# A change to a kernel

A Trainium2 kernel in raw Bass. Each change is traced through the code before it is run; then its result is given, and at the end why.

## The inputs

From the reference program:

~~~python
kernel_name = 'mk_xattn_seq_d4_seqx_r4_14c2b4'
~~~

The reference program's inputs, by name, type and shape:

~~~text
x: float32 [8, 256, 512]
ctx_2048: float32 [8, 256, 512]
mask_BxS2_ik0: int32 [8, 256]
L0_xattn_ln1_w: float32 [512]
L0_xattn_ln1_b: float32 [512]
L0_xattn_ln2_w: float32 [512]
L0_xattn_ln2_b: float32 [512]
L0_xattn_maa_x: float32 [512]
L0_xattn_maa_w1: float32 [512, 160]
L0_xattn_maa_w2: float32 [5, 32, 512]
L0_xattn_maa_stack: float32 [1, 5, 512]
L0_xattn_time_decay: float32 [512]
L0_xattn_td_w1: float32 [512, 64]
L0_xattn_td_w2: float32 [64, 512]
L0_xattn_u: float32 [32, 16, 1]
L0_xattn_Wr: float32 [512, 512]
L0_xattn_Wk: float32 [512, 512]
L0_xattn_Wv: float32 [512, 512]
L0_xattn_Wg: float32 [512, 512]
L0_xattn_Wo: float32 [512, 512]
L0_xattn_gn_w: float32 [512]
L0_xattn_gn_b: float32 [512]
L0_xattn_ffn_maa_k: float32 [512]
L0_xattn_ffn_maa_r: float32 [512]
L0_xattn_Wfk: float32 [512, 512]
L0_xattn_Wfr: float32 [512, 512]
L0_xattn_Wfv: float32 [512, 512]
L1_xattn_q_w: float32 [512, 512]
L1_xattn_q_b: float32 [512]
L1_xattn_kv_w: float32 [512, 1024]
L1_xattn_kv_b: float32 [1024]
L1_xattn_out_w: float32 [512, 512]
L1_xattn_out_b: float32 [512]
L1_xattn_postnorm_w: float32 [512]
L1_xattn_mlp_w1: float32 [512, 2048]
L1_xattn_mlp_b1: float32 [2048]
L1_xattn_mlp_w2: float32 [2048, 512]
L1_xattn_mlp_b2: float32 [512]
L2_xattn_ln1_w: float32 [512]
L2_xattn_ln1_b: float32 [512]
L2_xattn_ln2_w: float32 [512]
L2_xattn_ln2_b: float32 [512]
L2_xattn_maa_x: float32 [512]
L2_xattn_maa_w1: float32 [512, 160]
L2_xattn_maa_w2: float32 [5, 32, 512]
L2_xattn_maa_stack: float32 [5, 512]
L2_xattn_time_decay: float32 [512]
L2_xattn_decay_w1: float32 [512, 64]
L2_xattn_decay_w2: float32 [64, 512]
L2_xattn_faaaa: float32 [32, 16]
L2_xattn_Wr: float32 [512, 512]
L2_xattn_Wk: float32 [512, 512]
L2_xattn_Wv: float32 [512, 512]
L2_xattn_Wg: float32 [512, 512]
L2_xattn_Wo: float32 [512, 512]
L2_xattn_gn_w: float32 [512]
L2_xattn_gn_b: float32 [512]
L2_xattn_ffn_maa_k: float32 [512]
L2_xattn_ffn_maa_r: float32 [512]
L2_xattn_ffn_Wk: float32 [512, 512]
L2_xattn_ffn_Wr: float32 [512, 512]
L2_xattn_ffn_Wv: float32 [512, 512]
L3_xattn_w_q: float32 [512, 512]
L3_xattn_w_k: float32 [512, 512]
L3_xattn_w_v: float32 [512, 512]
L3_xattn_w_o: float32 [512, 512]
L3_xattn_alpha: float32 []
~~~

## The kernel

This version passes the check below. Parts that the changes do not touch are left out, as marked.

~~~python
import numpy as np
from contextlib import ExitStack
import concourse.bass as bass
from concourse import mybir
F32 = mybir.dt.float32
F32R = mybir.dt.float32r
I32 = mybir.dt.int32
ALU = mybir.AluOpType
ACT = mybir.ActivationFunctionType
AX = mybir.AxisListType.X
P = 128
E = 512
NC = E // P
B = 8
T = 256
TT = T // P
S = 16
# ... lines 18 to 36 left out
def up_to(n, per, k):
    return n * per + k
# ... lines 39 to 41 left out
def wait_apart(eng, s, sem, value):
    eng.wait_ge(sem, value)
    eng.nop().then_inc(s["parted"], 1)
def in_step(t, j):
    return 0 <= (t - 1 if j in IN_C else t + 2 if j in IN_F else t + 1) < B
class Step:
    def __init__(self, layer, t, u=None):
        tt = t if u is None else u * 2 + t
        self.first_t, self.t, self.parity = t, tt, t % 2
        self.wkv, self.behind = 0 <= t < B, in_step(t, C_OT)
        self.ahead, self.first = in_step(t, A_XK), in_step(t, F_XT)
        self.nb, self.nc = tt + B * layer, tt + (B * layer - 1)
        self.na, self.nf = tt + (B * layer + 1), tt + (B * layer + 2)
        self.steps = tt + (2 + (B + 3) * layer)
        made = [sum(in_step(i, j) for i in range(-2, t) for j in range(p, NJ, 2)) + B * layer * NJ // 2
                for p in range(2)]
        self.fills = [m if u is None else u * NJ + m for m in made]
        self.jobs = sum(made) if u is None else u * (2 * NJ) + sum(made)
    def job(self, j):
        return self.jobs + sum(in_step(self.first_t, i) for i in range(j + 1))
    def fills_before(self, j):
        return self.fills[j % 2] + sum(in_step(self.first_t, i) for i in range(j % 2, j, 2))
# ... lines 64 to 73 left out
def rwkv_layer(nc, layer, k, sems, w, x_src, x_dst):
    ident, stT, s0, selr, red, head8 = k["ident"], k["stT"], k["s0"], k["selr"], k["red"], k["head8"]
    tag = f"r{layer}_"
    with ExitStack() as ctx:
        def sb(name, shape, dt=F32):
            return ctx.enter_context(nc.sbuf_tensor(tag + name, shape, dt))
        wr, wk, wv, wg, wo = (sb(n, [P, NC, E]) for n in ("wr", "wk", "wv", "wg", "wo"))
# ... lines 81 to 88 left out
        kT = [sb(f"kT{i}", [P, NC, T]) for i in range(2)]
# ... lines 90 to 119 left out
        D, V, O = k["D"], k["V"], k["O"]
        dcm = [d[:, :, :].rearrange("p b (c t) -> p (b c) t", t=T) for d in D]
        s = sems
        xs = x_src.rearrange("b (s p) e -> b p s e", p=P)
# ... lines 124 to 129 left out
        with nc.Block() as block:
            @block.sync
            def _(sp):
# ... lines 133 to 141 left out
                def body(st):
                    if st.behind:
                        sp.dma_start(tm(xr), xs[st.t - 1]).then_inc(s["x_residual"], 16)
                    if st.first:
                        if st.ahead:
                            wait_apart(sp, s, s["dense"], st.job(A_CF))
                        sp.dma_start(tm(a0), xs[st.t + 2]).then_inc(s["x_loaded"], 16)
                        wait_apart(sp, s, s["x_loaded"], up_to(st.nf, 16, 16))
                    if st.behind:
                        wait_apart(sp, s, s["x_new"], up_to(st.nc, 1, 1))
                        sp.dma_start(xd[st.t - 1], tm(xr)).then_inc(s["x_stored"], 16)
                        sp.wait_ge(s["x_stored"], up_to(st.nc, 16, 16))
                    step_end(sp, st)
                pipeline(sp, layer, body)
            @block.tensor
            def _(pe):
                pe.wait_ge(s["weights"], up_to(layer, 16 * 14, 16 * 14))
                pe.wait_ge(s["zeros"], up_to(layer, 7, 7))
                def free(st, j):
                    wait(pe, s[f"free{j % 2}"], st.fills_before(j))
                    return job_of(st, j)
# ... lines 163 to 268 left out
                def body(st):
                    if st.wkv:
                        spread_v(st, 0)
                    for g in range(NG):
                        if st.wkv and g >= 1:
                            spread_v(st, g)
                        for j in SLOTS[g]:
                            if in_step(st.first_t, j):
                                dense(st, j)
                        if st.wkv and g >= 1:
                            reduce_heads(st, g - 1)
                    if st.wkv:
                        reduce_heads(st, NG - 1)
                        pe.wait_ge(s["reduced"], up_to(st.nb, NG, NG))
                    pe.wait_ge(s["dense"], st.job(NJ - 1))
                    step_end(pe, st)
                pipeline(pe, layer, body)
            @block.scalar
            def _(act):
                act.wait_ge(s["weights"], up_to(layer, 16 * 14, 16 * 14))
                act.wait_ge(s["zeros"], up_to(layer, 7, 7))
                def dense(st, j):
                    dt_, dc = job_of(st, j)
                    q = st.parity
                    def made():
                        act.wait_ge(s["dense"], st.job(j))
# ... lines 295 to 299 left out
                    elif j == C_GNT:
                        made()
                        for c in range(NC):
                            m = act.activation(cm(c0)[:, c, :], dc[:, c, :], ACT.Identity,
                                               bias=par[:, GNB, c:c + 1], scale=par[:, GNW, c:c + 1])
                        m.then_inc(fr, 1)
                    elif j in (C_XT, F_XT):
                        dst, lw, lb, row, batch = ((ext2, LN2W, LN2B, 0, st.t - 1) if j == C_XT
# ... lines 308 to 311 left out
                        for c in range(NC):
                            m = act.activation(dst[:, c, 1:T + 1], dc[:, c, :], ACT.Identity,
                                               bias=par[:, lb, c:c + 1], scale=par[:, lw, c:c + 1])
# ... lines 315 to 377 left out
                def body(st):
                    for g in range(NG):
                        if st.wkv:
                            wkv(st, g)
                            if g % 4 == 1 and g >= 4:
                                read_o(st, g // 4 - 1)
                        for j in SLOTS[g]:
                            if in_step(st.first_t, j):
                                dense(st, j)
                    if st.wkv:
                        read_o(st, NC - 1)
                        act.wait_ge(s["o_read"], up_to(st.nb, NC, NC))
                    if st.first:
                        act.wait_ge(s["tanh1"], up_to(st.nf, 5, 5))
                    if st.ahead:
                        act.wait_ge(s["v_high"], up_to(st.na, 1, 1))
                    if st.behind:
                        act.wait_ge(s["kk"], up_to(st.nc, 1, 1))
                    step_end(act, st)
                pipeline(act, layer, body)
            @block.gpsimd
            def _(pool):
# ... lines 400 to 437 left out
                def body(st):
                    for g in range(NG):
                        if st.wkv:
                            wkv(st, g)
                        if st.first and C_FK in SLOTS[g]:
                            _, mv, vare, rstd = norms["1"]
                            wait_apart(pool, s, s["moments1"], up_to(st.nf, 2, 2))
                            inverse_root(s["rstd1"], mv[:, :, 1], vare, rstd, st.nf, 1.0)
                        for j in SLOTS[g]:
                            if in_step(st.first_t, j):
                                dense(st, j)
                        if st.behind and g == 1:
                            scale_heads(st)
                    if st.wkv:
                        pool.wait_ge(s["rs_pool"], up_to(st.nb, len(ON_POOL), len(ON_POOL)))
                    if st.ahead:
                        pool.wait_ge(s["v_low"], up_to(st.na, 1, 1))
                        pool.wait_ge(s["mixed"], up_to(st.na, 5, 5))
                    if st.behind:
                        pool.wait_ge(s["rstd2"], up_to(st.nc, 2, 2))
                    if st.first:
                        pool.wait_ge(s["rstd1"], up_to(st.nf, 2, 2))
                    step_end(pool, st)
                pipeline(pool, layer, body)
            @block.vector
            def _(dve):
# ... lines 464 to 497 left out
                def dense(st, j):
                    dt_, dc = job_of(st, j)
                    q = st.parity
                    def made():
                        dve.wait_ge(s["dense"], st.job(j))
# ... lines 503 to 505 left out
                    if j == C_OT:
# ... lines 507 to 515 left out
                        dve.tensor_reduce(hsum, o, AX, ALU.add).then_inc(s["hsum"], 1)
# ... lines 517 to 521 left out
                    elif j == C_GNT:
                        read(j)
                        dve.scalar_tensor_tensor(out=cm(c0), in0=cm(c0), scalar=0.5, in1=gT[1 - q][:, :, :],
                                                 op0=ALU.mult, op1=ALU.mult).then_inc(s["gated"], 1)
                    elif j == C_WO:
                        made()
                        dve.wait_ge(s["x_residual"], up_to(st.nc, 16, 16))
                        dve.tensor_tensor(tm(xr), tm(xr), dt_[:, :, :], ALU.add).then_inc(fr, 1)
# ... lines 530 to 540 left out
                    elif j == C_FV:
                        made()
                        read(C_FR)
                        dve.scalar_tensor_tensor(out=tm(c0), in0=tm(c0), scalar=1.0, in1=dt_[:, :, :],
                                                 op0=ALU.add, op1=ALU.mult).then_inc(fr, 1)
                        read(j)
                        dve.scalar_tensor_tensor(out=xr[:, :], in0=c0[:, :], scalar=0.5, in1=xr[:, :],
                                                 op0=ALU.mult, op1=ALU.add).then_inc(s["x_new"], 1)
# ... lines 549 to 553 left out
                    elif j in MIXES:
# ... lines 555 to 558 left out
                        for c in range(NC):
                            m = dve.scalar_tensor_tensor(out=cm((m0, m1)[turn % 2])[:, c, :], in0=dc[:, c, :],
                                                         scalar=par[:, MAAK + f, c:c + 1], in1=cm(sx)[:, c, :],
                                                         op0=ALU.add, op1=ALU.mult).then_inc(s["shift_mixed"], 1)
                        dve.wait_ge(s["shift_mixed"], up_to(st.na, 20, 4 * turn + 4))
                        dve.nop().then_inc(fr, 1)
                    elif j == A_PG:
                        dve.wait_ge(s["g_tanh"], up_to(st.na, 1, 1))
                        dve.scalar_tensor_tensor(out=gT[1 - q][:, :, :], in0=cm(a0), scalar=1.0, in1=dc,
                                                 op0=ALU.add, op1=ALU.mult).then_inc(fr, 1)
# ... lines 569 to 571 left out
                        for c in range(NC):
                            dve.scalar_tensor_tensor(out=cm(a0)[:, c, :], in0=rT[1 - q][:, c, :],
                                                     scalar=par[:, BONUS, c:c + 1], in1=kT[1 - q][:, c, :],
                                                     op0=ALU.mult, op1=ALU.mult).then_inc(s["ruk"], 1)
# ... lines 576 to 578 left out
                    elif j == A_VT:
                        made()
                        read(A_CF)
                        dve.tensor_tensor(uv[1 - q][:, :, :].rearrange("p s (h j) -> p (s h) j", j=S),
                                          dt_[:, :, :].rearrange("p s (h j) -> p (s h) j", j=S),
                                          coef.unsqueeze(2).broadcast_to([P, TT * NC * HT, S]), ALU.mult).then_inc(fr, 1)
                def wkv(st, g):
# ... lines 586 to 589 left out
                    for half in range(2):
                        dve.wait_ge(s["spread"], up_to(st.nb, 2 * NG, 2 * g + half + 1))
                        dve.tensor_tensor(drive[:, 2 * half:2 * half + 2, 1:T],
                                          V[half][:, :].rearrange("p (i t) -> p i t", i=2)[:, :, 0:T - 1], k_,
                                          ALU.mult).then_inc(s["kv"], 1)
# ... lines 595 to 599 left out
                    dve.tensor_tensor_scan(state[g % 2][:, :, :].rearrange("p j t -> p (j t)"),
                                           wrep[:, :, :].rearrange("p j t -> p (j t)"),
                                           drive[:, :, :].rearrange("p j t -> p (j t)"),
                                           0.0, ALU.mult, ALU.add).then_inc(s["scanned"], 1)
                    if g not in ON_POOL:
                        dve.wait_ge(s["scanned"], up_to(st.nb, NG, g + 1))
                        dve.tensor_tensor(state[g % 2][:, :, :], state[g % 2][:, :, :],
                                          rT[st.parity][:, c:c + 1, :].broadcast_to([P, 4, T]),
                                          ALU.mult).then_inc(s["rs"], 1)
                def body(st):
                    for g in range(NG):
                        if st.wkv:
                            wkv(st, g)
                        if st.behind and g == 1:
# ... lines 614 to 617 left out
                            dve.tensor_scalar(hve, hvar, 1.0 / S, EPS, ALU.mult, ALU.add).then_inc(s["hve"], 1)
# ... lines 619 to 632 left out
                    if st.ahead:
                        dve.wait_ge(s[f"free{A_VT % 2}"], st.read(A_VT))
# ... lines 635 to 645 left out
NH = 16
DH = 32
KEYS = 2 * T
# ... lines 649 to 654 left out
L_Q, L_KX, L_VX, L_P = 0, 1, 2, 3
# ... lines 656 to 659 left out
L_NEXT = (L_CT, L_KC, L_KC2, L_VC, L_VC2, L_XT)
# ... lines 661 to 664 left out
def latent_jobs(n, j, buffers):
    before = sum(i % 2 in buffers for i in L_NEXT) if not isinstance(n, int) or n >= 0 else 0
    per = NJ_L // 2 * len(buffers)
    own = sum(in_latent(n, i) for i in range(j) if i % 2 in buffers)
    return (n * per if not isinstance(n, int) or n >= 0 else 0) + (before + own)
def latent_layer(nc, k, s, w, ctx_dram, mask, x_src, x_dst):
    ident, nhalf = k["ident"], k["nhalf"]
    with ExitStack() as ctx:
        def sb(name, shape, dt=F32):
            return ctx.enter_context(nc.sbuf_tensor("l_" + name, shape, dt))
        wq, wk, wv, wo = (sb(n, [P, NC, E]) for n in ("wq", "wk", "wv", "wo"))
# ... lines 676 to 681 left out
        ctok = sb("ctok", [P, TT, E])
        xtok = sb("xtok", [P, TT, E])
# ... lines 684 to 688 left out
        kT = sb("kT", [P, NC, KEYS])
        v = sb("v", [P, KT, E])
        probs = [[sb(f"probs{i}{j}", [P, KEYS]) for j in range(TT)] for i in range(2)]
        ring = sb("ring", [P, 8, KT, T])
        small = sb("small", [P, 80])
        top = small[:, 0:2 * TT]
        neg = small[:, 4:4 + 2 * TT]
        squares, meane, rstd = (small[:, o:o + TT] for o in (8, 10, 12))
        total = small[:, 16:16 + TT * NH]
        inv = small[:, 48:48 + TT * NH]
        invT = probs[0][0][0:NH, 0:T]
        D, V, O = k["D"], k["V"], k["O"]
        dcm = [d[:, :, :].rearrange("p b (c t) -> p (b c) t", t=T) for d in D]
        hidden = ring[:, 0:4, :, :].rearrange("p a c t -> p (a c) t")
        cT, xT = hT[:, :, 0:T], hT[:, :, T:KEYS]
# ... lines 704 to 708 left out
        cs = ctx_dram.rearrange("b (s p) e -> b p s e", p=P)
        xs = x_src.rearrange("b (s p) e -> b p s e", p=P)
        xd = x_dst.rearrange("b (s p) e -> b p s e", p=P)
        def made_value(n, j):
            return latent_jobs(n, j, (0, 1)) + 1
        def fills_before(n, j):
            return latent_jobs(n, j, (j % 2,))
        def batches(eng, body):
            body(-1)
            with eng.Fori(0, B - 1) as n:
                body(n)
            body(B - 1)
        def batch_end(eng, n):
            eng.nop().then_inc(s["l_batch_done"], 1)
            wait_apart(eng, s, s["l_batch_done"], up_to(n, 5, 5))
        with nc.Block() as block:
            @block.sync
            def _(sp):
                for dst, name in ((wk, "wk"), (wv, "wv"), (wq, "wq")):
                    sp.dma_start(dst[:, :, :], w[name].rearrange("(c p) n -> p c n", p=P)).then_inc(s["l_weights"], 16)
                sp.dma_start(par[:, :], w["par"]).then_inc(s["l_weights"], 16)
                sp.dma_start(out_b[:, :], w["out_b"].partition_broadcast(P)).then_inc(s["l_weights"], 16)
                sp.dma_start(b2[:, :], w["b2"].partition_broadcast(P)).then_inc(s["l_weights"], 16)
                sp.dma_start(ctok[:, :, :], cs[0]).then_inc(s["l_ctx"], 16)
                sp.dma_start(xtok[:, :, :], xs[0]).then_inc(s["l_x"], 16)
                sp.dma_start(maski, mask[0].partition_broadcast(P)).then_inc(s["l_mask"], 16)
                sp.dma_start(wo[:, :, :], w["wo"].rearrange("(c p) n -> p c n", p=P)).then_inc(s["l_late_weights"], 16)
                sp.dma_start(expand[:, :], w["expand"]).then_inc(s["l_late_weights"], 16)
                for dst, name in ((w1, "w1"), (w2, "w2")):
                    sp.dma_start(dst[:, :, :], w[name].rearrange("(c p) n -> p c n", p=P)).then_inc(s["l_late_weights"], 16)
                def batch(n):
                    if in_latent(n, L_CT):
                        wait_apart(sp, s, s["l_dense"], latent_jobs(n, L_Q, (0, 1)))
                        wait_apart(sp, s, s["l_ctx"], up_to(n, 16, 16))
                        sp.dma_start(ctok[:, :, :], cs[n + 1]).then_inc(s["l_ctx"], 16)
                        wait_apart(sp, s, s["l_masked"], up_to(n, TT * NH, TT * NH))
                        wait_apart(sp, s, s["l_mask"], up_to(n, 16, 16))
                        sp.dma_start(maski, mask[n + 1].partition_broadcast(P)).then_inc(s["l_mask"], 16)
                        wait_apart(sp, s, s["l_biased"], up_to(n, 1, 1))
                        wait_apart(sp, s, s["l_x"], up_to(n, 16, 16))
                        sp.dma_start(xtok[:, :, :], xs[n + 1]).then_inc(s["l_x"], 16)
                    batch_end(sp, n)
                    wait_apart(sp, s, s["l_new"], up_to(n, 1, 1))
                    sp.dma_start(xd[n], xnew[:, :, :]).then_inc(s["l_stored"], 16)
# ... lines 753 to 755 left out
                sp.wait_ge(s["l_stored"], up_to(B - 1, 16, 16))
            @block.tensor
            def _(pe):
                pe.wait_ge(s["l_weights"], 16 * 6)
                pe.wait_ge(s["l_zeros"], 2)
                def batch(n):
                    def free(j):
                        wait(pe, s[f"l_free{j % 2}"], fills_before(n, j))
                        return D[j % 2], dcm[j % 2]
                    def evacuated(j):
                        pe.wait_ge(s[f"l_free{j % 2}"], fills_before(n, j) + 1)
                    def done(m):
                        m.then_inc(s["l_dense"], 1)
# ... lines 769 to 817 left out
                    this, more = in_latent(n, L_Q), in_latent(n, L_CT)
# ... lines 819 to 872 left out
                    if this:
# ... lines 874 to 881 left out
                        pe.wait_ge(s["l_dense"], made_value(n, L_M2))
# ... lines 883 to 887 left out
            def _(act):
                act.wait_ge(s["l_weights"], 16 * 6)
                def batch(n):
                    def made(j):
                        act.wait_ge(s["l_dense"], made_value(n, j))
                        return D[j % 2], dcm[j % 2]
                    def done(m, j):
                        m.then_inc(s[f"l_free{j % 2}"], 1)
# ... lines 896 to 899 left out
                    def exps(h):
                        act.wait_ge(s["l_neg"], up_to(n, NH, h + 1))
                        for tt in range(TT):
                            p_ = probs[h % 2][tt]
                            act.activation(p_[:, :], p_[:, :], ACT.Exp, bias=neg[:, TT * (h % 2) + tt:TT * (h % 2) + tt + 1],
                                           scale=1.0 / DH, accum_out=total[:, tt * NH + h:tt * NH + h + 1])\
# ... lines 906 to 911 left out
                    def read_o(c):
                        act.wait_ge(s["l_values"], up_to(n, NC, c + 1))
                        act.activation(aT[:, c, :], O[c % 2][:, 0:T], ACT.Copy).then_inc(s["l_o_read"], 1)
                    this, more = in_latent(n, L_Q), in_latent(n, L_CT)
# ... lines 916 to 945 left out
                    if this:
                        act.wait_ge(s["l_residual"], up_to(n, 1, 1))
                        for tt in range(TT):
                            act.activation(scratch[:, tt, :], attended[:, tt, :], ACT.Square,
                                           accum_out=squares[:, tt:tt + 1]).then_inc(s["l_squares"], 1)
# ... lines 951 to 954 left out
                    if this:
# ... lines 956 to 959 left out
                        for part in range(4):
                            _, dc = made(L_H + part)
                            for i in range(4):
                                o = 4 * part + i
                                m = act.activation(hidden[:, o, :], dc[:, i, :], ACT.Gelu_apprx_tanh,
                                                   bias=par[:, B1 + o:B1 + o + 1])
                            done(m, L_H + part)
                        act.wait_ge(s[f"l_free{(L_H + 3) % 2}"], fills_before(n, L_H + 3) + 1)
# ... lines 968 to 970 left out
            def _(pool):
# ... lines 972 to 974 left out
                def batch(n, first):
                    if not first:
                        wait_apart(pool, s, s["l_stored"], up_to(n - 1, 16, 16))
                    pool.wait_ge(s["l_x"], up_to(n, 16, 16))
                    for tt in range(TT):
                        pool.tensor_tensor(xnew[:, tt, :], xtok[:, tt, :], b2[:, :], ALU.add).then_inc(s["l_xnew"], 1)
                    pool.wait_ge(s["l_values"], up_to(n, NC, NC))
                    for tt in range(TT):
                        pool.tensor_tensor(xb[:, tt, :], xtok[:, tt, :], out_b[:, :], ALU.add).then_inc(s["l_xb"], 1)
                    pool.wait_ge(s["l_xnew"], up_to(n, TT, TT))
                    pool.wait_ge(s["l_xb"], up_to(n, TT, TT))
                    pool.nop().then_inc(s["l_biased"], 1)
                    wait_apart(pool, s, s["l_squares"], up_to(n, 2, 2))
                    pool.tensor_scalar(meane, squares, 1.0 / E, RMS_EPS, ALU.mult, ALU.add).then_inc(s["l_rstd"], 1)
                    pool.wait_ge(s["l_rstd"], up_to(n, 2, 1))
                    pool.tensor_tensor(rstd, meane, nhalf[:, :], ALU.pow).then_inc(s["l_rstd"], 1)
                    pool.wait_ge(s["l_rstd"], up_to(n, 2, 2))
                    batch_end(pool, n)
                batch(0, True)
                with pool.Fori(1, B) as n:
                    batch(n, False)
            @block.vector
            def _(dve):
                dve.wait_ge(s["l_weights"], 16 * 6)
                dve.wait_ge(s["l_zeros"], 2)
                def batch(n):
                    def made(j):
                        dve.wait_ge(s["l_dense"], made_value(n, j))
                        return D[j % 2], dcm[j % 2]
                    def done(m, j):
                        m.then_inc(s[f"l_free{j % 2}"], 1)
                    def mask_and_max(h):
                        if h >= 2:
                            dve.wait_ge(s["l_dense"], made_value(n, L_P + h - 2))
                        for tt in range(TT):
                            wait_apart(dve, s, s["l_scores"], up_to(n, TT * NH, TT * h + tt + 1))
                            dve.tensor_tensor_reduce(probs[h % 2][tt][:, :], V[tt][:, :], maskb[:, :], 1.0, MASKED,
                                                     ALU.add, ALU.max, top[:, TT * (h % 2) + tt:TT * (h % 2) + tt + 1])\
# ... lines 1013 to 1015 left out
                        dve.tensor_scalar(neg[:, at], top[:, at], -1.0 / DH, None, ALU.mult).then_inc(s["l_neg"], 1)
# ... lines 1017 to 1021 left out
                    this, more = in_latent(n, L_Q), in_latent(n, L_CT)
                    if this:
                        dve.wait_ge(s["l_mask"], up_to(n, 16, 16))
                        dve.tensor_scalar(maskb[:, 0:T], maski, 0.0, MASKED, ALU.is_equal, ALU.mult)\
                           .then_inc(s["l_bias"], 1)
                        _, dc = made(L_Q)
                        for hh in range(4):
                            r = slice(DH * hh, DH * hh + DH)
                            m = dve.tensor_tensor(qz[r, :, hh, :], dc[r, :, :],
                                                  par[r, QB:QB + NC].unsqueeze(2).broadcast_to([DH, NC, T]), ALU.add)
                        done(m, L_Q)
                        dve.wait_ge(s["l_bias"], up_to(n, 1, 1))
                        for h in range(NH + 2):
                            if h < NH:
                                mask_and_max(h)
                            if 1 <= h <= NH and (h - 1) % 2 == 1:
                                evacuate(h - 1)
                        dve.wait_ge(s["l_exp"], up_to(n, TT * NH, TT * NH))
                        dve.reciprocal(inv, total).then_inc(s["l_inv"], 1)
                        _, dc = made(L_RB)
                        dve.wait_ge(s["l_o_read"], up_to(n, NC, NC))
                        m = dve.tensor_tensor(aT[:, :, :], aT[:, :, :], dc, ALU.mult)
                        done(m, L_RB)
                        dve.wait_ge(s[f"l_free{L_RB % 2}"], fills_before(n, L_RB) + 1)
                        dve.nop().then_inc(s["l_scaled"], 1)
                        dt_, _ = made(L_OUT)
                        dve.wait_ge(s["l_biased"], up_to(n, 1, 1))
                        done(dve.tensor_tensor(attended, xb[:, :, :], dt_[:, :, :], ALU.add), L_OUT)
                        dve.wait_ge(s[f"l_free{L_OUT % 2}"], fills_before(n, L_OUT) + 1)
                        dve.nop().then_inc(s["l_residual"], 1)
                        dve.wait_ge(s["l_rstd"], up_to(n, 2, 2))
                        for tt in range(TT):
                            dve.tensor_scalar(xn[:, tt, :], attended[:, tt, :], rstd[:, tt:tt + 1], None, ALU.mult)\
                               .then_inc(s["l_normed"], 1)
                    if more:
                        _, dc = made(L_XT)
                        done(dve.tensor_copy(xT, dc), L_XT)
                    if this:
                        dt_, _ = made(L_M2)
                        done(dve.tensor_tensor(xnew[:, :, :], xnew[:, :, :], dt_[:, :, :], ALU.add), L_M2)
                        dve.wait_ge(s[f"l_free{L_M2 % 2}"], fills_before(n, L_M2) + 1)
# ... lines 1063 to 1119 stand in the diff
                        for r in range(2):
                            o = 2 * half + r
                            for c in range(NC):
                                m = pe.matmul(D[half][:, r, :], a[:, c, o * P:(o + 1) * P], b_[:, c, :],
                                              start=(c == 0), stop=(c == NC - 1))
# ... lines 1125 to 1183 stand in the diff
                    for half in range(2):
# ... lines 1185 to 1243 stand in the diff
v_low g_tanh ruk""".split()
# ... lines 1245 to 1251 stand in the diff
        def sb(name, shape, dt=F32):
            return ctx.enter_context(nc.sbuf_tensor(name, shape, dt))
        s = {n: ctx.enter_context(nc.semaphore("s_" + n)) for n in ["constants", "rounded", "parted"] + RWKV_SEMS + LATENT_SEMS + CROSS_SEMS}
        k = dict(
            ident=sb("ident", [P, P]), stT=sb("stT", [P, B, 2, NC]), s0=sb("s0", [P, B, NC, S]),
            selr=sb("selr", [P, S, P], F32R), red=sb("red", [P, 4, 32]), head8=sb("head8", [P, HT]),
            nhalf=sb("nhalf", [P, TT]),
            D=[ctx.enter_context(nc.psum_tensor(f"D{i}", [P, 2, 512], F32)) for i in range(2)],
            V=[ctx.enter_context(nc.psum_tensor(f"V{i}", [P, 512], F32)) for i in range(2)],
            O=[ctx.enter_context(nc.psum_tensor(f"O{i}", [P, 512], F32)) for i in range(2)],
        )
        with nc.sbuf_tensor("sel", [P, S, P], F32) as sel, nc.Block() as block:
            @block.sync
            def _(sp):
                for dst, name in ((k["ident"], "c_ident"), (sel, "c_sel"), (k["red"], "c_red"), (k["head8"], "c_head8"),
                                  (k["stT"], "state_rows"), (k["s0"], "state_heads")):
                    sp.dma_start(dst[tuple([slice(None)] * len(dst.shape))], t[name]).then_inc(s["constants"], 16)
                sp.wait_ge(s["constants"], 16 * 6)
            @block.vector
            def _(dve):
                dve.memset(k["nhalf"][:, :], -0.5).then_inc(s["rounded"], 1)
                dve.wait_ge(s["constants"], 16 * 6)
                dve.tensor_copy(k["selr"][:, :, :], sel[:, :, :]).then_inc(s["rounded"], 1)
                dve.wait_ge(s["rounded"], 2)
        def rw(i):
            return {n: t[f"r{i}_{n}"] for n in ("w1", "w2", "td1", "td2", "Wk", "Wv", "Wr", "Wg", "Wo", "Wfr", "Wfk", "Wfv", "par")}
        rwkv_layer(nc, 0, k, s, rw(0), t["x"], scratch[0])
        latent_layer(nc, k, s, {n: t["l_" + n] for n in ("wq", "wk", "wv", "wo", "w1", "w2", "par", "expand", "out_b", "b2")},
                     t["ctx"], t["mask"], scratch[0], scratch[1])
        rwkv_layer(nc, 1, k, s, rw(1), scratch[1], scratch[2])
        cross_layer(nc, k, s, {n: t["x_" + n] for n in ("wq", "wk", "wv", "wo", "alpha")}, t["ctx"], scratch[2], out)
def laid_out(inputs):
    a = {n: np.asarray(x) for n, x in inputs.items()}
# ... lines 1285 to 1294 left out
    t = {
        "x": a["x"], "ctx": ctx, "mask": a["mask_BxS2_ik0"].reshape(B, 1, T),
        "c_ident": np.eye(P, dtype=np.float32), "c_sel": sel, "c_red": red,
        "c_head8": (head[:, None] == np.arange(HT)[None, :]).astype(np.float32),
        "state_rows": ctx[:, 0:2].reshape(B, 2, NC, P).transpose(3, 0, 1, 2),
        "state_heads": ctx[:, 2:2 + S].reshape(B, NC, P, S).transpose(2, 0, 1, 3),
    }
    for i, pre, names in ((0, "L0_xattn_", ("td_w1", "td_w2", "u", "Wfk", "Wfr", "Wfv")),
# ... lines 1303 to 1305 left out
        stack = g("maa_stack").reshape(5, E)
        vectors = [g("ln1_w"), g("ln1_b"), g("maa_x"), *stack, g("time_decay"), u.reshape(E), g("gn_w"), g("gn_b"),
                   g("ln2_w"), g("ln2_b"), g("ffn_maa_k"), g("ffn_maa_r")]
        t |= {f"r{i}_w1": g("maa_w1"), f"r{i}_w2": g("maa_w2").reshape(5 * DM, E), f"r{i}_td1": td1, f"r{i}_td2": td2,
# ... lines 1310 to 1313 left out
    kvw, kvb = g("kv_w").reshape(E, E, 2), g("kv_b").reshape(E, 2)
    t |= {"l_wq": g("q_w"), "l_wk": kvw[:, :, 0], "l_wv": kvw[:, :, 1], "l_wo": g("out_w"), "l_w1": g("mlp_w1"),
          "l_w2": g("mlp_w2"),
          "l_par": np.concatenate([cols(v) for v in (g("q_b"), kvb[:, 0], kvb[:, 1], g("postnorm_w"), g("mlp_b1"))], axis=1),
          "l_expand": (np.arange(NH)[:, None] == np.arange(E)[None, :] // DH).astype(np.float32),
          "l_out_b": g("out_b").reshape(1, E), "l_b2": g("mlp_b2").reshape(1, E)}
    g = lambda n: a["L3_xattn_" + n]
    t |= {"x_wq": g("w_q"), "x_wk": g("w_k"), "x_wv": g("w_v"), "x_wo": g("w_o").T, "x_alpha": g("alpha").reshape(1, 1)}
    return {n: np.ascontiguousarray(x) for n, x in t.items()}
def kernel(**inputs):
# ... lines 1324 to 1327 left out
    t = {n[3:]: nc.dram_tensor(n, x.shape, mybir.dt.from_np(x.dtype), kind="ExternalInput").ap()
# ... lines 1329 to 1333 left out
~~~

## The check

Each version is built for the chip and then run in the instruction-level simulator with its race detector on. The run must end, and the outputs must be finite and agree with the reference within bounds. A version can fail by a data race, a semaphore race, a deadlock, NaN or inf, wrong values, a read of memory that it has not written, or a refusal by the build. The simulator fills memory that was never written with NaN and refuses most reads of bytes that still belong to an earlier tile.

## Change 1, to the kernel above

~~~diff
--- before.py
+++ after.py
@@ -1063,57 +1063,82 @@
                         dve.nop().then_inc(s["l_new"], 1)
                         batch_end(dve, n)
                 batches(dve, batch)
-X_CT, X_XT, X_K, X_V, X_S, X_PT, X_O = range(7)
+X_S, X_CT, X_XT, X_PT, X_K, X_O, X_V = range(7)
+X_NEXT = (X_CT, X_XT, X_K, X_V)
+X_IN_D = ((X_CT, X_K, X_V), (X_XT, X_O))
+class CrossBatch:
+    def __init__(self, n, u=None):
+        self.n, self.parity = (n if u is None else u * 2 + n), n % 2
+        self.this, self.more = n >= 0, n + 1 < B or u is not None
+    def has(self, j):
+        return self.more if j in X_NEXT else self.this
+    def before(self, j, kinds, first):
+        own = sum(self.has(i) for i in kinds if i < j)
+        if not self.this:
+            return first + own
+        return self.n * len(kinds) + (first + sum(i in X_NEXT for i in kinds) + own)
+    def made(self, j):
+        return self.before(j, range(7), 4) + 1
+    def buffer(self, j):
+        return 0 if j in X_IN_D[0] else 1
+    def fills_before(self, j):
+        return self.before(j, X_IN_D[self.buffer(j)], 2)
 def cross_layer(nc, k, s, w, ctx_dram, x_src, out):
     ident = k["ident"]
     scale = float(E) ** -0.5
     with ExitStack() as ctx:
         def sb(name, shape, dt=F32):
             return ctx.enter_context(nc.sbuf_tensor("x_" + name, shape, dt))
+        def pair(name, shape):
+            return [sb(f"{name}{i}", shape) for i in range(2)]
         wq, wk, wv, wo = (sb(n, [P, NC, E]) for n in ("wq", "wk", "wv", "wo"))
         wkq = sb("wkq", [P, NC, E])
         wvo = sb("wvo", [P, NC, E])
         alpha = sb("alpha", [P, 1])
-        ctok = sb("ctok", [P, TT, E])
-        xtok = sb("xtok", [P, TT, E])
-        cT = sb("cT", [P, NC, T])
-        xT = sb("xT", [P, NC, T])
-        kT = sb("kT", [P, NC, T])
-        v = sb("v", [P, TT, E])
+        ctok, xtok = pair("ctok", [P, TT, E]), pair("xtok", [P, TT, E])
+        cT, xT, kT = pair("cT", [P, NC, T]), pair("xT", [P, NC, T]), pair("kT", [P, NC, T])
+        v, y = pair("v", [P, TT, E]), pair("y", [P, TT, E])
         probs = sb("probs", [P, TT, T])
         pT = sb("pT", [P, TT, T])
-        y = sb("y", [P, TT, E])
         small = sb("small", [P, 32])
         top, neg, total, inv, gain = (small[:, 4 * i:4 * i + TT] for i in range(5))
-        D = k["D"]
+        D, S_, PT_ = k["D"], k["V"], k["O"]
         dcm = [d[:, :, :].rearrange("p b (c t) -> p (b c) t", t=T) for d in D]
         cs = ctx_dram.rearrange("b (s p) e -> b p s e", p=P)
         xs = x_src.rearrange("b (s p) e -> b p s e", p=P)
         yd = out.rearrange("b (s p) e -> b p s e", p=P)
-        def made_value(n, j):
-            return up_to(n, 7, j + 1 + 4)
-        def fills_before(n, j):
-            return up_to(n, 4 - j % 2, j // 2 + 2)
-        def batch_end(eng, n):
+        def batch_end(eng, b):
             eng.nop().then_inc(s["x_batch_done"], 1)
-            wait_apart(eng, s, s["x_batch_done"], up_to(n, 4, 4))
+            wait_apart(eng, s, s["x_batch_done"], up_to(b.n, 4, 4))
+        def batches(eng, body):
+            body(CrossBatch(-1))
+            body(CrossBatch(0))
+            with eng.Fori(0, (B - 2) // 2) as u:
+                body(CrossBatch(1, u))
+                body(CrossBatch(2, u))
+            body(CrossBatch(B - 1))
         with nc.Block() as block:
             @block.sync
             def _(sp):
-                for dst, name in ((wq, "wq"), (wk, "wk"), (wv, "wv"), (wo, "wo")):
-                    sp.dma_start(dst[:, :, :], w[name].rearrange("(c p) n -> p c n", p=P)).then_inc(s["x_weights"], 16)
-                sp.dma_start(alpha[:, :], w["alpha"].partition_broadcast(P)).then_inc(s["x_weights"], 16)
-                with sp.Fori(0, B) as n:
-                    sp.dma_start(ctok[:, :, :], cs[n]).then_inc(s["x_ctx"], 16)
-                    sp.dma_start(xtok[:, :, :], xs[n]).then_inc(s["x_x"], 16)
-                    wait_apart(sp, s, s["x_y"], up_to(n, 2, 2))
-                    sp.dma_start(yd[n], y[:, :, :]).then_inc(s["x_out"], 16)
-                    sp.wait_ge(s["x_out"], up_to(n, 16, 16))
-                    batch_end(sp, n)
+                for dst, name, sem in ((wk, "wk", "x_weights"), (wq, "wq", "x_weights"),
+                                       (wv, "wv", "x_weights_v"), (wo, "wo", "x_weights_v")):
+                    sp.dma_start(dst[:, :, :], w[name].rearrange("(c p) n -> p c n", p=P)).then_inc(s[sem], 16)
+                sp.dma_start(alpha[:, :], w["alpha"].partition_broadcast(P)).then_inc(s["x_weights_v"], 16)
+                def batch(b):
+                    if b.more:
+                        sp.dma_start(ctok[1 - b.parity][:, :, :], cs[b.n + 1]).then_inc(s["x_ctx"], 16)
+                        sp.dma_start(xtok[1 - b.parity][:, :, :], xs[b.n + 1]).then_inc(s["x_x"], 16)
+                    if b.this:
+                        if not isinstance(b.n, int) or b.n >= 1:
+                            wait_apart(sp, s, s["x_out"], up_to(b.n, 16, 0))
+                        batch_end(sp, b)
+                        sp.dma_start(yd[b.n], y[b.parity][:, :, :]).then_inc(s["x_out"], 16)
+                batches(sp, batch)
+                sp.wait_ge(s["x_out"], up_to(B - 1, 16, 16))
             @block.tensor
             def _(pe):
-                pe.wait_ge(s["x_weights"], 16 * 5)
-                for i, (a, b_) in enumerate(((wk, wq), (wv, wo))):
+                for i, (a, b_, sem, n) in enumerate(((wk, wq, "x_weights", 2), (wv, wo, "x_weights_v", 3))):
+                    pe.wait_ge(s[sem], 16 * n)
                     for half in range(2):
                         if i:
                             pe.wait_ge(s[f"x_free{half}"], i)
@@ -1125,59 +1150,67 @@
                         m.then_inc(s["x_dense"], 1)
                 pe.wait_ge(s["x_free0"], 2)
                 pe.wait_ge(s["x_free1"], 2)
-                def batch(n):
+                def batch(b):
                     def free(j):
-                        pe.wait_ge(s[f"x_free{j % 2}"], fills_before(n, j))
-                        return D[j % 2], dcm[j % 2]
+                        i = b.buffer(j)
+                        pe.wait_ge(s[f"x_free{i}"], b.fills_before(j))
+                        return D[i], dcm[i]
                     def evacuated(j):
-                        pe.wait_ge(s[f"x_free{j % 2}"], fills_before(n, j) + 1)
+                        pe.wait_ge(s[f"x_free{b.buffer(j)}"], b.fills_before(j) + 1)
                     def done(m):
                         m.then_inc(s["x_dense"], 1)
-                    for j, src, loaded in ((X_CT, ctok, "x_ctx"), (X_XT, xtok, "x_x")):
-                        pe.wait_ge(s[loaded], up_to(n, 16, 16))
-                        _, dc = free(j)
-                        for c in range(NC):
+                    here, there = b.parity, 1 - b.parity
+                    if b.this:
+                        for tt in range(TT):
+                            for c in range(NC):
+                                m = pe.matmul(S_[tt][:, 0:T], xT[here][:, c, tt * P:(tt + 1) * P], kT[here][:, c, :],
+                                              start=(c == 0), stop=(c == NC - 1))
+                        done(m)
+                    if b.more:
+                        for j, src, loaded in ((X_CT, ctok[there], "x_ctx"), (X_XT, xtok[there], "x_x")):
+                            pe.wait_ge(s[loaded], up_to(b.n, 16, 32))
+                            _, dc = free(j)
+                            for c in range(NC):
+                                for tt in range(TT):
+                                    m = pe.transpose(dc[:, c, tt * P:(tt + 1) * P], src[:, tt, c * P:(c + 1) * P],
+                                                     ident[:, :])
+                            done(m)
+                    if b.this:
+                        pe.wait_ge(s["x_exp"], up_to(b.n, TT, TT))
+                        for kt in range(TT):
                             for tt in range(TT):
-                                m = pe.transpose(dc[:, c, tt * P:(tt + 1) * P], src[:, tt, c * P:(c + 1) * P],
+                                m = pe.transpose(PT_[kt][:, tt * P:(tt + 1) * P], probs[:, tt, kt * P:(kt + 1) * P],
                                                  ident[:, :])
                         done(m)
-                    _, dc = free(X_K)
-                    for o in range(NC):
-                        for c in range(NC):
-                            m = pe.matmul(dc[:, o, :], wkq[:, c, o * P:(o + 1) * P], cT[:, c, :],
-                                          start=(c == 0), stop=(c == NC - 1))
-                    done(m)
-                    dt_, _ = free(X_V)
-                    for tt in range(TT):
-                        for c in range(NC):
-                            m = pe.matmul(dt_[:, tt, :], cT[:, c, tt * P:(tt + 1) * P], wvo[:, c, :],
-                                          start=(c == 0), stop=(c == NC - 1))
-                    done(m)
-                    evacuated(X_K)
-                    dt_, _ = free(X_S)
-                    for tt in range(TT):
-                        for c in range(NC):
-                            m = pe.matmul(dt_[:, tt, 0:T], xT[:, c, tt * P:(tt + 1) * P], kT[:, c, :],
-                                          start=(c == 0), stop=(c == NC - 1))
-                    done(m)
-                    evacuated(X_S)
-                    _, dc = free(X_PT)
-                    for kt in range(TT):
-                        for tt in range(TT):
-                            m = pe.transpose(dc[:, kt, tt * P:(tt + 1) * P], probs[:, tt, kt * P:(kt + 1) * P],
-                                             ident[:, :])
-                    done(m)
-                    evacuated(X_PT)
-                    dt_, _ = free(X_O)
-                    for tt in range(TT):
-                        for kt in range(TT):
-                            m = pe.matmul(dt_[:, tt, :], pT[:, kt, tt * P:(tt + 1) * P], v[:, kt, :],
-                                          start=(kt == 0), stop=(kt == TT - 1))
-                    done(m)
-                with pe.Fori(0, B) as n:
-                    batch(n)
-                    pe.wait_ge(s["x_dense"], made_value(n, X_O))
-                    batch_end(pe, n)
+                    if b.more:
+                        evacuated(X_CT)
+                        evacuated(X_XT)
+                        _, dc = free(X_K)
+                        for o in range(NC):
+                            for c in range(NC):
+                                m = pe.matmul(dc[:, o, :], wkq[:, c, o * P:(o + 1) * P], cT[there][:, c, :],
+                                              start=(c == 0), stop=(c == NC - 1))
+                        done(m)
+                    if b.this:
+                        pe.wait_ge(s["x_pt_read"], up_to(b.n, TT, TT))
+                        dt_, _ = free(X_O)
+                        for tt in range(TT):
+                            for kt in range(TT):
+                                m = pe.matmul(dt_[:, tt, :], pT[:, kt, tt * P:(tt + 1) * P], v[here][:, kt, :],
+                                              start=(kt == 0), stop=(kt == TT - 1))
+                        done(m)
+                    if b.more:
+                        evacuated(X_K)
+                        dt_, _ = free(X_V)
+                        for tt in range(TT):
+                            for c in range(NC):
+                                m = pe.matmul(dt_[:, tt, :], cT[there][:, c, tt * P:(tt + 1) * P], wvo[:, c, :],
+                                              start=(c == 0), stop=(c == NC - 1))
+                        done(m)
+                        evacuated(X_V)
+                    if b.this:
+                        batch_end(pe, b)
+                batches(pe, batch)
             @block.scalar
             def _(act):
                 for i, dst in enumerate((wkq, wvo)):
@@ -1185,59 +1218,62 @@
                         act.wait_ge(s["x_dense"], 2 * i + half + 1)
                         act.activation(dst[:, 2 * half:2 * half + 2, :], D[half][:, :, :], ACT.Copy)\
                            .then_inc(s[f"x_free{half}"], 1)
-                def batch(n):
-                    def made(j):
-                        act.wait_ge(s["x_dense"], made_value(n, j))
-                        return D[j % 2], dcm[j % 2]
-                    def done(m, j):
-                        m.then_inc(s[f"x_free{j % 2}"], 1)
-                    _, dc = made(X_CT)
-                    done(act.activation(cT[:, :, :], dc, ACT.Copy), X_CT)
-                    _, dc = made(X_XT)
-                    done(act.activation(xT[:, :, :], dc, ACT.Copy), X_XT)
-                    _, dc = made(X_K)
-                    done(act.activation(kT[:, :, :], dc, ACT.Copy), X_K)
-                    act.wait_ge(s["x_neg"], up_to(n, 1, 1))
-                    dt_, _ = D[X_S % 2], None
-                    for tt in range(TT):
-                        m = act.activation(probs[:, tt, :], dt_[:, tt, 0:T], ACT.Exp, bias=neg[:, tt:tt + 1],
-                                           scale=scale, accum_out=total[:, tt:tt + 1])
-                    done(m, X_S)
-                    _, dc = made(X_PT)
-                    done(act.activation(pT[:, :, :], dc[:, 0:TT, :], ACT.Copy), X_PT)
-                with act.Fori(0, B) as n:
-                    batch(n)
-                    act.wait_ge(s["x_free1"], fills_before(n, X_PT) + 1)
-                    batch_end(act, n)
+                def batch(b):
+                    def copy(j, dst):
+                        i = b.buffer(j)
+                        act.wait_ge(s["x_dense"], b.made(j))
+                        act.activation(dst[:, :, :], dcm[i], ACT.Copy).then_inc(s[f"x_free{i}"], 1)
+                    if b.this:
+                        act.wait_ge(s["x_neg"], up_to(b.n, 1, 1))
+                        for tt in range(TT):
+                            act.activation(probs[:, tt, :], S_[tt][:, 0:T], ACT.Exp, bias=neg[:, tt:tt + 1],
+                                           scale=scale, accum_out=total[:, tt:tt + 1]).then_inc(s["x_exp"], 1)
+                    if b.more:
+                        copy(X_XT, xT[1 - b.parity])
+                    if b.this:
+                        act.wait_ge(s["x_dense"], b.made(X_PT))
+                        for kt in range(TT):
+                            act.activation(pT[:, kt, :], PT_[kt][:, 0:T], ACT.Copy).then_inc(s["x_pt_read"], 1)
+                    if b.more:
+                        copy(X_K, kT[1 - b.parity])
+                    if b.this:
+                        batch_end(act, b)
+                batches(act, batch)
             @block.vector
             def _(dve):
-                dve.wait_ge(s["x_weights"], 16 * 5)
-                def batch(n):
+                dve.wait_ge(s["x_weights_v"], 16 * 3)
+                def batch(b):
                     def made(j):
-                        dve.wait_ge(s["x_dense"], made_value(n, j))
-                        return D[j % 2], dcm[j % 2]
-                    dt_, _ = made(X_V)
-                    dve.tensor_copy(v[:, :, :], dt_[:, :, :]).then_inc(s["x_free1"], 1)
-                    dt_, _ = made(X_S)
-                    dve.tensor_reduce(top, dt_[:, :, 0:T], AX, ALU.max).then_inc(s["x_top"], 1)
-                    dve.wait_ge(s["x_top"], up_to(n, 1, 1))
-                    dve.tensor_scalar(neg, top, -scale, None, ALU.mult).then_inc(s["x_neg"], 1)
-                    dve.wait_ge(s["x_free0"], fills_before(n, X_S) + 1)
-                    dve.reciprocal(inv, total).then_inc(s["x_inv"], 1)
-                    dve.wait_ge(s["x_inv"], up_to(n, 1, 1))
-                    dve.tensor_scalar(gain, inv, alpha[:, 0:1], None, ALU.mult).then_inc(s["x_gain"], 1)
-                    dve.wait_ge(s["x_gain"], up_to(n, 1, 1))
-                    dve.wait_ge(s["x_x"], up_to(n, 16, 16))
-                    dt_, _ = made(X_O)
-                    for tt in range(TT):
-                        m = dve.scalar_tensor_tensor(out=y[:, tt, :], in0=dt_[:, tt, :], scalar=gain[:, tt:tt + 1],
-                                                     in1=xtok[:, tt, :], op0=ALU.mult, op1=ALU.add)
-                        m.then_inc(s["x_y"], 1)
-                    dve.wait_ge(s["x_y"], up_to(n, 2, 2))
-                    dve.nop().then_inc(s["x_free0"], 1)
-                with dve.Fori(0, B) as n:
-                    batch(n)
-                    batch_end(dve, n)
+                        dve.wait_ge(s["x_dense"], b.made(j))
+                    if b.this:
+                        made(X_S)
+                        for tt in range(TT):
+                            dve.tensor_reduce(top[:, tt:tt + 1], S_[tt][:, 0:T], AX, ALU.max).then_inc(s["x_top"], 1)
+                        dve.wait_ge(s["x_top"], up_to(b.n, TT, TT))
+                        dve.tensor_scalar(neg, top, -scale, None, ALU.mult).then_inc(s["x_neg"], 1)
+                    if b.more:
+                        made(X_CT)
+                        dve.tensor_copy(cT[1 - b.parity][:, :, :], dcm[0]).then_inc(s["x_free0"], 1)
+                    if b.this:
+                        dve.wait_ge(s["x_exp"], up_to(b.n, TT, TT))
+                        dve.reciprocal(inv, total).then_inc(s["x_inv"], 1)
+                        dve.wait_ge(s["x_inv"], up_to(b.n, 1, 1))
+                        dve.tensor_scalar(gain, inv, alpha[:, 0:1], None, ALU.mult).then_inc(s["x_gain"], 1)
+                        dve.wait_ge(s["x_gain"], up_to(b.n, 1, 1))
+                        dve.wait_ge(s["x_x"], up_to(b.n, 16, 16))
+                        made(X_O)
+                        for tt in range(TT):
+                            dve.scalar_tensor_tensor(out=y[b.parity][:, tt, :], in0=D[1][:, tt, :],
+                                                     scalar=gain[:, tt:tt + 1], in1=xtok[b.parity][:, tt, :],
+                                                     op0=ALU.mult, op1=ALU.add).then_inc(s["x_y"], 1)
+                        dve.wait_ge(s["x_y"], up_to(b.n, TT, TT))
+                        dve.nop().then_inc(s["x_free1"], 1)
+                    if b.more:
+                        made(X_V)
+                        dve.tensor_copy(v[1 - b.parity][:, :, :], D[0][:, :, :]).then_inc(s["x_free0"], 1)
+                    if b.this:
+                        batch_end(dve, b)
+                batches(dve, batch)
 RWKV_SEMS = """weights zeros step_done dense free0 free1 spread kv s0_in wrep scanned rs rs_pool reduced o_read
 x_residual x_new x_stored x_loaded centred squared hsum hvar hve hrs gn_scaled gated stats1 moments1 rstd1 normed1
 stats2 moments2 rstd2 normed2 shifted1 shifted2 mix0 mix2 kk tanh1 shift_mixed mixed tanh_d decay v v_high
@@ -1245,7 +1281,8 @@
 LATENT_SEMS = """l_batch_done l_weights l_late_weights l_xb l_xnew l_zeros l_ctx l_x l_mask l_bias l_dense l_free0 l_free1 l_scores l_masked
 l_neg l_exp l_values l_o_read l_inv l_scaled l_attended l_residual l_squares l_biased l_rstd l_normed l_new
 l_stored""".split()
-CROSS_SEMS = """x_batch_done x_weights x_ctx x_x x_dense x_free0 x_free1 x_top x_neg x_inv x_gain x_y x_out""".split()
+CROSS_SEMS = """x_batch_done x_weights x_weights_v x_ctx x_x x_dense x_free0 x_free1 x_exp x_pt_read x_top x_neg
+x_inv x_gain x_y x_out""".split()
 def four_layers(nc, t, out):
     scratch = [nc.dram_tensor(f"x_after_{i}", [B, T, E], F32, kind="Internal").ap() for i in range(3)]
     with ExitStack() as ctx:
~~~

### Trace

1. The hunks in order.
 - Job numbers become S=0, CT=1, XT=2, PT=3, K=4, O=5, V=6. `CrossBatch` computes the `x_dense` and `x_free0/1` values.
 - `ctok`, `xtok`, `cT`, `xT`, `kT`, `v`, `y` become pairs. Scores move to `k["V"]` and probability transposes to `k["O"]`.
 - `batches` runs -1, 0, a loop over 1..6, then 7.
 - SP: weights split over `x_weights` and `x_weights_v`; loads go one batch ahead; stores come after `batch_end`.
 - PE: order S, CT, XT, PT, K, O, V, waiting on `x_exp` and `x_pt_read`.
 - ACT: exps, XT copy, pT copies, K copy. DVE: maxima, CT copy, gain, y, V copy.
 - `CROSS_SEMS` gains `x_weights_v`, `x_exp`, `x_pt_read`.

2. `x_dense` counts. The weight products add 4. Batch -1 has `this` false, so made(CT)=5, XT=6, K=7, V=8. Batch 0 adds `first`=4 plus four X_NEXT jobs: S=9, CT=10, XT=11, PT=12, K=13, O=14, V=15. Batch 3 starts at 21+8+1=30 for S, which is 8+3·7+1. Batch 7 has only S, PT, O: 58, 59, 60. PE issues in numeric order, so every value fits.

3. Buffer fills. D[0] carries CT, K, V: 2, 3, 4 in batch -1, then 5, 6, 7 in batch 0. D[1] carries XT, O: XT=2 in batch -1, then 3 and 4; batch 1 starts at 2+3=5; batch 7 has O at 14+3=17 with no XT. The increments are the DVE copy (CT), the ACT copy (K), the DVE copy (V) on `x_free0`, and the ACT copy (XT), the DVE nop (O) on `x_free1`. Each refill waits for the previous release, so the two incrementing engines alternate. The preamble gives 1 and 2 on each, from ACT only. These counts hold.

4. Can scores in V[0..1] be overwritten while read? PE issues S of batch n+1 after it waited in batch n on `x_exp` ≥ 2n+2. The exps waited on `x_neg`, which follows both reductions. The PT banks are rewritten only after PE waited on `x_pt_read` in the previous batch. Two D tensors at two banks each, plus two V and two O, make eight banks. Each `S_[tt]` and `PT_[kt]` is a bank of its own, so no first matmul disturbs another open group.

5. SBUF hazards. `kT[here]` and `xT[here]` were written in the previous batch, and PE passed `evacuated(X_K)` and `evacuated(X_XT)` there. `v[here]` is covered by `evacuated(X_V)`. `pT` is rewritten by ACT after made(PT) of n+1, which lies after O of n in PE order. `probs` is rewritten after batch end n, and PE's transposes of n lie before V of n, whose evacuation PE waited for. `total` is read by the reciprocal before DVE reaches batch end. Closed.

6. The y stores. SP in batch n waits for `x_out` ≥ 16n, then batch end n, then stores `y[parity]`. DVE writes the same y at n+2, after batch end n+1, before which SP saw 16(n+1), so store n has landed. Only one store is in flight at a time. DVE waits `x_y` ≥ 2n+2 before its batch end, so the data exist. The final wait is for 112+16=128. Closed.

7. Batch ends. SP, PE, ACT and DVE each add one, against `up_to(b.n, 4, 4)`; batch -1 adds nothing. Four and four agree. Fori(0, 3) gives n = 1..6 with parity 1 and 0, matching u·2+1 and u·2+2.

8. Deadlock? PE at n waits for `x_exp` after issuing S, CT, XT. ACT's exps need `x_neg`, DVE's `x_neg` needs only S. K needs the CT and XT copies, neither of which needs a later PE job. O needs pT and the XT release. SP's batch end needs only earlier stores. No cycle.

9. The loads. Batch -1: `sp.dma_start(ctok[1 - b.parity]...)`, where -1 % 2 = 1, so it fills ctok[0] from cs[0]; the same for xtok[0]. `b.this` is false, so no wait and no `batch_end` follow. Batch 0 then issues ctok[1] from cs[1] and xtok[1] from xs[1] at once. `wait_apart` on `x_out` is skipped for n = 0, and the batch end comes after the loads. Hence both ctok loads increment `x_ctx` with nothing between them, and both xtok loads increment `x_x`.

10. Does a wait depend on that count? PE in batch -1 runs `pe.wait_ge(s[loaded], up_to(b.n, 16, 32))` = 16 and then transposes ctok[0]. With two loads in flight, the 16 can be made up of, say, 12 increments of the first load and 4 of the second. The Trainium skill's DMA page states exactly this: 16 engines finish independently, and two DMAs in flight on one semaphore let a wait pass before the first has landed; the issuing queue does not order completions. The same holds for `x_x` ≥ 16 before xtok[0] is transposed.

11. Does anything hold the second load back? PE does weight products first, which only delays its wait; no line makes either wait see a settled count. The weight DMAs do not order it either: SP issues them before both loads and waits for neither `x_weights` nor `x_weights_v`. The latent layer has `wait_apart(sp, s, s["l_ctx"], up_to(n, 16, 16))` before its next load; here there is none. The removed loop had a batch end between loads, which is the protection lost.

12. Is this confined to the start? In batch 1, SP loads after batch end 0, and PE reached that only after waiting for 32 on both semaphores. So loads from n=1 on are separated. The target for batch 1 is 48, with a single load outstanding. DVE's `x_x` ≥ 16 in batch 0 lies beside the second load too, but X_O data follow.

13. Other items. `x_weights` has 2 DMAs against 32, `x_weights_v` 3 against 48, both full totals. Per-partition space: six weights at 8 KiB, fourteen 4 KiB halves of pairs, two 2 KiB tiles and small, about 108 KiB, well inside. Operands stay legal: no Pool or DMA touches PSUM.

14. Weighing: counts, banks and buffers hold. The one fault is the unseparated first two loads on `x_ctx` and `x_x`, present on every schedule because SP has no wait between them. The detector is expected to report the wait for 16 as met by different increments; a data race on ctok[0] is its consequence and the second choice.

Verdict before the run: it fails with a semaphore race (chance of passing: 8 in 100).

### Result

The version failed with a semaphore race.

~~~text
SemaphoreRace: PE (I-17231) waits for semaphore $185 s_x_ctx >= 16, which can be met by SP (I-17120) (incremented it to 16) and also by SP (I-17122) (incremented it to 32): on hardware the wait may pass after either.
~~~

## Trying a fix

Steps 9 to 11 found this: PE's wait on `s_x_ctx >= 16` in batch -1 can be met by I-17120 or I-17122, the two `ctok` loads. SP must see each full count before the next load; `x_x` has the same slip for `xtok`.

~~~diff
--- before.py
+++ after.py
@@ -1127,4 +1127,7 @@
                 def batch(b):
                     if b.more:
+                        if b.this:
+                            wait_apart(sp, s, s["x_ctx"], up_to(b.n, 16, 16))
+                            wait_apart(sp, s, s["x_x"], up_to(b.n, 16, 16))
                         sp.dma_start(ctok[1 - b.parity][:, :, :], cs[b.n + 1]).then_inc(s["x_ctx"], 16)
                         sp.dma_start(xtok[1 - b.parity][:, :, :], xs[b.n + 1]).then_inc(s["x_x"], 16)
~~~

Before the loads of batch n, n + 1 loads have gone out on each semaphore, so 16n + 16 is the full count and is reachable; batch -1 takes no wait. The next increments then come after those that PE and DVE count. The waits depend only on SP's earlier loads, so no cycle appears, and no space is added. The remaining risk is a second fault hidden by the first, though the other counts agree when recounted. Chance of passing: 88 in 100.

The patched version passed the check.

The run confirms that the two waits remove the race; the patched version was not run on a chip. The patch cures the fault and gives up the overlap of the first two pairs of loads. From batch 1 on, the batch end already supplies that order, so the waits add none there. No run tested the `x_x` line alone. "SP must see each full count" is one way; a semaphore per buffer is another.

## Why change 1 failed

Among loads that each add 16 to one semaphore, an increment that a wait does not count is safe only when it is ordered after the wait or after the increments that the wait counted. The Trainium skill's page "DMA: Bandwidth & Descriptors" gives the reason: a load's increments arrive separately from up to 16 engines. Before the change, the batch end between loads gave that order.

A chip could be harmed (not run): PE might transpose `ctok[0]` with partitions still stale, which that page reports for one trn2 test program. The weight products before the wait make it less likely but order nothing.

The trace in hindsight. Steps 9 and 10 decided it, and both hold.

Step 3 is false where it says "the two incrementing engines alternate". On `x_free0` the order is DVE (CT), ACT (K), DVE (V), then DVE (CT) of the next batch. On `x_free1` ACT (XT) and DVE (O) alternate only from batch 0 on, up to O of batch 6: XT of batch -1 and XT of batch 0 are both ACT, and O of batch 6 and O of batch 7 are both DVE. The counts stand.

Step 12 leaves DVE's `x_x` wait for 16 in batch 0 half closed. PE waits for `x_x` at 32 before it issues X_O, so DVE's data are safe, though its wait has the same ambiguity as PE's. The added `x_x` line removes that too.

The patched version passed, which supports the closed counts, banks and batch ends as far as the simulator tests them.

To carry over. When loads are moved one batch ahead, walk the issuing queue through the prologue and first batch. Where some wait stops at the count that stands before a load on the same semaphore, check that the load is ordered after that wait, or after a wait that has seen that full count. A batch end or store wait skipped at the start can leave two such loads in flight. Loads that are only waited for as a total, like those on `x_weights`, need no order among themselves.
